# A change to a kernel

A Trainium2 kernel in Tile for eight cores. Each change is traced through the code before it is run; then its result is given, and at the end why.

## The inputs

From the reference program:

~~~python
kernel_name = 'mk_adaln_d1_jaxref_r8_351b4a'
~~~

The reference program's inputs, by name, type and shape, before any split over the cores:

~~~text
L0_attn_x: bfloat16 [4, 512, 128]
L0_attn_Wq: bfloat16 [128, 128]
L0_attn_bq: bfloat16 [128]
L0_attn_Wk: bfloat16 [128, 128]
L0_attn_bk: bfloat16 [128]
L0_attn_Wv: bfloat16 [128, 128]
L0_attn_bv: bfloat16 [128]
L0_attn_Wo: bfloat16 [128, 128]
L0_attn_bo: bfloat16 [128]
L0_attn_Wrf: bfloat16 [1, 16, 8, 64]
L0_ffn_Wqkv: bfloat16 [6, 128, 3072]
L0_ffn_q_scale: bfloat16 [6, 64]
L0_ffn_k_scale: bfloat16 [6, 64]
L0_ffn_Wo: bfloat16 [6, 1024, 128]
L0_ffn_ln_g: bfloat16 [6, 128]
L0_ffn_ln_b: bfloat16 [6, 128]
L0_ffn_W1: bfloat16 [6, 128, 682]
L0_ffn_b1: bfloat16 [6, 682]
L0_ffn_W2: bfloat16 [6, 341, 128]
L0_ffn_b2: bfloat16 [6, 128]
L0_c: bfloat16 [4, 128]
L0_wmod: bfloat16 [128, 768]
~~~

## The kernel

This version passes the check below. Parts that the changes do not touch are left out, as marked.

~~~python
import numpy as np
import concourse.bass as bass
import concourse.tile as tile
from concourse import mybir
F32 = mybir.dt.float32
BF16 = mybir.dt.bfloat16
ALU = mybir.AluOpType
ACT = mybir.ActivationFunctionType
L = 6
H = 16
T = 256
HB = 34
W = T + HB
NK = T + 33
NQ = T + 1
BLKS = [(0, 65), (65, 64), (129, 64), (193, 64)]
CK = [(0, 129), (129, 128)]
KB = 97
EPS_LN = 1e-5
INNER = 341
RG = [list(range(8))]
def input_shard_spec():
    b = ("core_a", "core_b")
    return {"L0_attn_x": (b, None, None), "L0_c": (b, None)}
def _tables():
    f = np.arange(32)
    h = 2.0 * f
    inv = 1.0 / 10000.0 ** (h / 64.0)
    sc = (h + 0.4 * 64) / (1.4 * 64)
    def tab(t, sign):
        t = np.asarray(t, np.float64)
        ang = t[None, :] * inv[:, None]
        s = sc[:, None] ** (sign * (t - 111.0)[None, :] / 16.0)
        r = np.stack([np.cos(ang) * s, -np.sin(ang) * s, np.sin(ang) * s], 1)
        return np.tile(r, (4, 1, 1))
    own = np.concatenate([tab(np.arange(256), 1), tab(np.arange(256), -1)], 1)
    halo = np.concatenate([tab(np.arange(-33, 1), -1), tab([-1, 0], 1)], 2)
    return np.concatenate([own.reshape(128, -1), halo.reshape(128, -1)], 1).astype(np.float32)
def _masks():
    m = np.full((2, 128, NQ), -1e30, np.float32)
    for half in range(2):
        for (q0, nq) in BLKS:
            for i in range(nq):
                for a in range(KB):
                    ok = i <= a <= i + 32
                    if half == 0 and q0 == 0 and i >= 1 and a < 33:
                        ok = False
                    if ok:
                        m[half, a, q0 + i] = 0.0
    return np.concatenate([m[:, :, 0:129], m[:, :, 0:129], m[:, :, 129:], m[:, :, 129:]], 2)
def _consts():
    c = {}
    c["ident"] = np.eye(128, dtype=np.float32)
    p = np.arange(128)[:, None]
    m = np.arange(128)[None, :]
    c["b32"] = (p // 32 == m // 32).astype(np.float32)
    c["den"] = np.ones((128, 64), np.float32)
    c["mean"] = np.full((128, 128), 1.0 / 128, np.float32)
    c["cen"] = (np.eye(128) - 1.0 / 128).astype(np.float32)
    bm = np.zeros((128, 16), np.float32)
    for p in range(128):
        bm[p, p // 8] = 1.0
    c["bmask"] = bm
    hm = np.zeros((128, 8, 128), np.float32)
    for cc in range(8):
        for p in range(128):
            hd = 2 * cc + p // 64
            hm[p, cc, hd * 8:hd * 8 + 8] = 1.0
    c["hmask"] = hm.reshape(128, 1024)
    bo = np.zeros((128, 128), np.float32)
    bo[:64, :64] = 1.0
    bo[64:, 64:] = 1.0
    c["bones"] = bo
    names = list(c)
    offs, cols = {}, 0
    for n in names:
        offs[n] = (cols, c[n].shape[1])
        cols += c[n].shape[1]
    return np.concatenate([c[n] for n in names], 1), offs
def kernel(tc, ins, outs):
    nc = tc.nc
# ... lines 82 to 84 left out
    with es:
        cp = es.enter_context(tc.tile_pool(name="cp", bufs=1))
        wk = es.enter_context(tc.tile_pool(name="wk", bufs=2))
        wk3 = es.enter_context(tc.tile_pool(name="wk3", bufs=3))
        ps = es.enter_context(tc.tile_pool(name="ps", bufs=1, space=bass.MemoryType.PSUM))
        def bankA():
            return ps.tile([128, 512], F32, name="bankA", bufs=2)
        def bankM():
            return ps.tile([128, 512], F32, name="bankM", bufs=1)
        def bankD():
            return ps.tile([128, 512], F32, name="bankD", bufs=1)
        def bankS():
            return ps.tile([128, 2, 512], F32, name="bankS", bufs=1)
        def bankO():
            return ps.tile([128, 512], F32, name="bankO", bufs=2)
        V = nc.vector
        class _Act:
            def __init__(self):
                self.pre = None
                self.seen = []
            def _dep(self, inst, to):
                tc.add_manual_dep(inst.ins, to.ins.name, mybir.DependencyInfo(mybir.DependencyClass.NoSync, mybir.DependencyReason.DATA), reason="function set order")
            def load(self, name):
                p = nc.scalar.preload_act_table_set(name)
                for i in self.seen:
                    self._dep(p, i)
                self.pre, self.seen = p, []
            def _run(self, i, func=None):
                if func in (ACT.Square, ACT.Identity, ACT.Copy):
                    return i
                if self.pre is not None:
                    self._dep(i, self.pre)
                self.seen.append(i)
                return i
            def activation(self, **kw):
                return self._run(nc.scalar.activation(**kw), kw["func"])
            def copy(self, **kw):
                return self._run(nc.scalar.copy(**kw), ACT.Copy)
        S = _Act()
        G = nc.gpsimd
        MM = nc.tensor.matmul
        pid = nc.partition_id()
        half = pid % 2
        slot = (pid // 2) * 2
        x4 = cp.tile([128, 4, 128], BF16, name="x4")
        x_d = ins["L0_attn_x"][0]
        nc.sync.dma_start(out=x4[:, 0:2, :], in_=x_d[bass.ds((1 - half) * 256, 256), :].rearrange("(j p) d -> p j d", p=128))
        nc.sync.dma_start(out=x4[:, 2:4, :], in_=x_d[bass.ds(half * 256, 256), :].rearrange("(j p) d -> p j d", p=128))
        cn, co = _consts()
        cst32 = cn.astype(np.float32)
        cdram = nc.inline_tensor(cst32)
        cbf = cp.tile([128, cn.shape[1]], BF16, name="cbf")
        nc.gpsimd.dma_start(out=cbf[:], in_=cdram[:, :])
        def C(n):
            o, w = co[n]
            return cbf[:, o:o + w]
        ident = C("ident")
        b32 = C("b32")
        den = C("den")
        hmask = C("hmask").rearrange("p (g m) -> p g m", g=8)
        def load(name, shape, ap, eng=None):
            t = cp.tile(shape, BF16, name=name)
            (eng or nc.sync).dma_start(out=t[:], in_=ap)
            return t
        wa = cp.tile([128, 4, 128], BF16, name="wa")
        for j, n in enumerate(("Wq", "Wk", "Wv", "Wo")):
# ... lines 151 to 154 left out
        rows4 = cp.tile([4, 128], BF16, name="rows4")
        for j, n in enumerate(("bq", "bk", "bv", "bo")):
            nc.scalar.dma_start(out=rows4[j:j + 1, :], in_=ins["L0_attn_" + n].rearrange("(o p) -> o p", o=1))
        bvrow = load("bvrow", [1, 128], ins["L0_attn_bv"].rearrange("(o p) -> o p", o=1), nc.scalar)
        md = nc.inline_tensor(_masks())
        mask = cp.tile([128, 2 * NQ], BF16, name="mask")
        nc.gpsimd.dma_start(out=mask[:], in_=md[bass.ds(half, 1), :, :].rearrange("o p q -> p (o q)"))
        fl = np.zeros((2, 128, 1), np.float32)
        fl[1] = 1.0
        fd = nc.inline_tensor(fl)
        flag = cp.tile([128, 1], F32, name="flag")
        nc.gpsimd.dma_start(out=flag[:], in_=fd[bass.ds(half, 1), :, :].rearrange("o p q -> p (o q)"))
        td = nc.inline_tensor(_tables())
        tabf = cp.tile([128, 6 * 256 + 3 * 36], F32, name="tabf")
# ... lines 169 to 171 left out
        r6 = cp.tile([6, 128 * 3 + 682], BF16, name="r6")
# ... lines 173 to 178 left out
        wqkv = cp.tile([128, L, 3072], BF16, name="wqkv")
        qs6 = cp.tile([6, 2, 64], BF16, name="qs6")
        for qk, n in enumerate(("q_scale", "k_scale")):
            nc.scalar.dma_start(out=qs6[:, qk, :], in_=ins["L0_ffn_" + n][:, :])
        wo = cp.tile([128, L, 8, 128], BF16, name="wo")
        w1 = cp.tile([128, L, 682], BF16, name="w1")
        w2 = cp.tile([128, L, 3, 128], BF16, name="w2")
# ... lines 186 to 191 left out
        Vz = [cp.tile([128, 4, 1024], BF16, name="Vz0")]
        epsc = cp.tile([128, 1], F32, name="epsc")
        V.memset(epsc[:], EPS_LN)
        tiny = cp.tile([128, 1], F32, name="tiny")
        V.memset(tiny[:], 1e-30)
        SET = "natural_log_exp_and_others"
        S.load(SET)
        th = cp.tile([128, 1], F32, name="th")
        S.activation(out=th[:], in_=cvec[:], func=ACT.Exp, scale=-1.0)
        th1 = cp.tile([128, 1], F32, name="th1")
        V.tensor_scalar(out=th1[:], in0=th[:], scalar1=1.0, scalar2=None, op0=ALU.add)
        th2 = cp.tile([128, 1], F32, name="th2")
        V.reciprocal(out=th2[:], in_=th1[:])
        sc_ = cp.tile([128, 1], BF16, name="sc_")
        V.tensor_tensor(out=sc_[:], in0=th2[:], in1=cvec[:], op=ALU.mult)
# ... lines 207 to 209 left out
        mod = cp.tile([128, 6], F32, name="mod")
        V.tensor_copy(out=mod[:], in_=mps[:, 0:6])
        modp = cp.tile([128, 6], F32, name="modp")
        V.tensor_scalar(out=modp[:], in0=mod[:], scalar1=1.0, scalar2=None, op0=ALU.add)
        gsg = cp.tile([128, 6], F32, name="gsg")
        V.tensor_scalar(out=gsg[:], in0=mod[:], scalar1=0.0, scalar2=2.0, op0=ALU.is_ge, op1=ALU.mult)
        gab = cp.tile([128, 6], F32, name="gab")
        V.scalar_tensor_tensor(out=gab[:], in0=mod[:], scalar=-1.0, in1=mod[:], op0=ALU.mult, op1=ALU.max)
        V.tensor_scalar(out=gab[:], in0=gab[:], scalar1=0.25, scalar2=None, op0=ALU.max)
        gg = cp.tile([128, 6], F32, name="gg")
        V.scalar_tensor_tensor(out=gg[:], in0=gsg[:], scalar=-1.0, in1=gab[:], op0=ALU.add, op1=ALU.mult)
# ... lines 221 to 224 left out
        col = 4
# ... lines 226 to 230 left out
        CH = [(0, 128), (128, 128), (256, 85)]
# ... lines 232 to 237 left out
        vec = cp.tile([128, col], F32, name="vec")
        b1c = place["b1", 0, 0]
        V.tensor_copy(out=vec[:, 0:b1c], in_=vps[:, 0:b1c])
        lnb16 = cp.tile([128, 6], BF16, name="lnb16")
        V.tensor_copy(out=lnb16[:], in_=vps[:, place["ln_b"]:place["ln_b"] + 6])
        b1s = cp.tile([128, 36], F32, name="b1s")
# ... lines 244 to 247 left out
        qr6 = cp.tile([6, 2, 2, 4, 32], BF16, name="qr6")
# ... lines 249 to 254 left out
        scal = cp.tile([128, L, 2, 2], F32, name="scal")
        V.tensor_copy(out=scal[:], in_=sps[:, 0:24].rearrange("p (k x l) -> p l k x", k=2, x=2))
        def vcol(key, l):
            return vec[:, place[key] + l: place[key] + l + 1]
        hT = cp.tile([128, 512], BF16, name="hT")
        xT = cp.tile([128, W], F32, name="xT")
        ph = bankA()
        px = bankA()
        for j in range(4):
            st = wk.tile([128, V.BN_STATS_DIM], F32, name="st")
            V.bn_stats(out=st[:], in_=x4[:, j, :])
            mv = wk.tile([128, V.BN_AGGR_DIM], F32, name="mv")
            V.bn_aggr(out=mv[:], in_=st[:])
            rs = wk.tile([128, 1], F32, name="rs")
            lg = wk.tile([128, 1], F32, name="lg")
            S.activation(out=lg[:], in_=mv[:, 1:2], func=ACT.Ln, bias=epsc[:])
            S.activation(out=rs[:], in_=lg[:], func=ACT.Exp, scale=-0.5)
            xn = wk.tile([128, 128], BF16, name="xn")
# ... lines 273 to 275 left out
        S.activation(out=hT[:], in_=ph[:], func=ACT.Identity, scale=ca, bias=sa)
        gbo = cp.tile([128, 1], F32, name="gbo")
        V.tensor_tensor(out=gbo[:], in0=vec[:, 3:4], in1=ga, op=ALU.mult)
        V.tensor_scalar(out=xT[:], in0=px[:, 222:512], scalar1=gbo[:], scalar2=None, op0=ALU.add)
# ... lines 280 to 282 left out
        wT = cp.tile([128, 4, 128], BF16, name="wT")
        V.tensor_copy(out=wT[:], in_=wps[:].rearrange("p (a b) -> p a b", a=4))
        big = wk.tile([128, 8192], BF16, name="big", bufs=1)
        wbd = big[:, 4096:5120].rearrange("p (a b) -> p a b", a=16)
        bmask = C("bmask")
        V.tensor_tensor(out=wbd, in0=wrf[:].unsqueeze(1).to_broadcast([128, 16, 64]),
                        in1=bmask.unsqueeze(2).to_broadcast([128, 16, 64]), op=ALU.mult)
        nhf = big[:, 5120:6144].rearrange("p (a b) -> p a b", a=16)
        V.tensor_scalar(out=nhf, in0=bmask.unsqueeze(2).to_broadcast([128, 16, 64]), scalar1=-0.5, scalar2=None, op0=ALU.mult)
# ... lines 292 to 295 left out
        kT = cp.tile([128, 512], BF16, name="kT")
        V.tensor_scalar(out=kT[:], in0=kps[:], scalar1=vec[:, 1:2], scalar2=None, op0=ALU.add)
        ksq = cp.tile([128, 512], BF16, name="ksq")
        S.activation(out=ksq[:], in_=kps[:], func=ACT.Square, bias=vec[:, 1:2])
        qps = bankA()
        MM(qps[:, 0:W], lhsT=wT[:, 0, :], rhs=hT[:, 222:512], start=True, stop=True)
        qT = cp.tile([128, W], BF16, name="qT")
        V.tensor_scalar(out=qT[:], in0=qps[:, 0:W], scalar1=vec[:, 0:1], scalar2=None, op0=ALU.add)
        va = cp.tile([128, 4, 129], BF16, name="va")
        V.memset(va[:, :, 128:129], 1.0)
        vp = bankA()
        onesr = cp.tile([1, 128], BF16, name="onesr")
        V.memset(onesr[:], 1.0)
        for j in range(4):
            MM(vp[:, j * 128:(j + 1) * 128], lhsT=hT[:, j * 128:(j + 1) * 128], rhs=wT[:, 2, :], start=True, stop=False)
            MM(vp[:, j * 128:(j + 1) * 128], lhsT=onesr[:], rhs=bvrow[:], start=False, stop=True)
        V.tensor_copy(out=va[:, :, 0:128], in_=vp[:].rearrange("p (a b) -> p a b", a=4))
        alpha = big[:, 0:4096].rearrange("p (a b) -> p a b", a=4)
        for j in range(4):
            for hh in range(2):
                lp = bankO()
                MM(lp[:], lhsT=kT[:, j * 128:(j + 1) * 128], rhs=wbf[:, hh * 512:(hh + 1) * 512], start=True, stop=False)
                MM(lp[:], lhsT=ksq[:, j * 128:(j + 1) * 128], rhs=nhff[:, hh * 512:(hh + 1) * 512], start=False, stop=True)
                S.activation(out=alpha[:, j, hh * 512:(hh + 1) * 512], in_=lp[:], func=ACT.Exp)
        D = cp.tile([128, 8], F32, name="D")
        Db = cp.tile([128, 8], BF16, name="Db")
        nbd = big[:, 6144:7168].rearrange("p (a b) -> p a b", a=8)
        dbd = big[:, 7168:8192].rearrange("p (a b) -> p a b", a=8)
        phi = wk.tile([128, 8, W], BF16, name="phi", tag="KR")
        for c in range(8):
            np_ = bankM()
            for j in range(4):
                MM(np_[:, 0:129], lhsT=alpha[:, j, c * 128:(c + 1) * 128], rhs=va[:, j, :], start=(j == 0), stop=(j == 3))
            V.tensor_tensor(out=nbd[:, c, :], in0=np_[:, 0:128], in1=hmask[:, c, :], op=ALU.mult)
            V.tensor_copy(out=D[:, c:c + 1], in_=np_[:, 128:129])
            pp = bankO()
            MM(pp[:, 0:W], lhsT=wbf[:, c * 128:(c + 1) * 128], rhs=qT[:], start=True, stop=True)
            S.activation(out=phi[:, c, :], in_=pp[:, 0:W], func=ACT.Exp)
        V.tensor_copy(out=Db[:], in_=D[:])
        zp = bankA()
        MM(zp[:, 0:8], lhsT=C("bones"), rhs=Db[:], start=True, stop=True)
        D2 = cp.tile([128, 8], F32, name="D2")
        V.scalar_tensor_tensor(out=D2[:], in0=zp[:, 0:8], scalar=1e-6, in1=D[:], op0=ALU.mult, op1=ALU.add)
        for c in range(8):
            V.tensor_scalar(out=dbd[:, c, :], in0=hmask[:, c, :], scalar1=D2[:, c:c + 1], scalar2=None, op0=ALU.mult)
        nm = bankO()
        for c in range(8):
            MM(nm[:, 0:W], lhsT=nbd[:, c, :], rhs=phi[:, c, :], start=(c == 0), stop=(c == 7))
        dn = bankO()
        for c in range(8):
            MM(dn[:, 0:W], lhsT=dbd[:, c, :], rhs=phi[:, c, :], start=(c == 0), stop=(c == 7))
        rdn = cp.tile([128, W], F32, name="rdn")
        V.reciprocal(out=rdn[:], in_=dn[:, 0:W])
        ctx = cp.tile([128, W], BF16, name="ctx")
        V.tensor_tensor(out=ctx[:], in0=nm[:, 0:W], in1=rdn[:], op=ALU.mult)
        op_ = bankA()
        MM(op_[:, 0:W], lhsT=wT[:, 3, :], rhs=ctx[:], start=True, stop=True)
        x1 = cp.tile([128, W], F32, name="x1")
        V.scalar_tensor_tensor(out=x1[:], in0=op_[:, 0:W], scalar=ga, in1=xT[:], op0=ALU.mult, op1=ALU.add)
        def lnorm(src, src_bf, n, out_fn):
            cps = bankM()
            MM(cps[:, 0:n], lhsT=C("cen"), rhs=src_bf, start=True, stop=True)
            mp = cps if n <= 128 else bankA()
            MM(mp[:, 512 - n:512], lhsT=C("mean"), rhs=src_bf, start=True, stop=True)
            sq = wk.tile([128, W], BF16, name="sqln")
            S.activation(out=sq[:, 0:n], in_=cps[:, 0:n], func=ACT.Square)
            xc = wk.tile([128, W], F32, name="xc", bufs=1)
            V.tensor_tensor(out=xc[:, 0:n], in0=src, in1=mp[:, 512 - n:512], op=ALU.subtract)
            MM(cps[:, 0:n], lhsT=C("mean"), rhs=sq[:, 0:n], start=True, stop=True)
            S.activation(out=cps[:, 0:n], in_=cps[:, 0:n], func=ACT.Ln, bias=epsc[:])
            rstd = wk.tile([128, W], F32, name="rstd", bufs=1)
            S.activation(out=rstd[:, 0:n], in_=cps[:, 0:n], func=ACT.Exp, scale=-0.5)
            out_fn(xc[:, 0:n], rstd[:, 0:n])
        x1b = cp.tile([128, W], BF16, name="x1b")
        G.tensor_copy(out=x1b[:], in_=x1[:])
        ysh = cp.tile([128, T + 1], F32, name="ysh")
        ysb = wk.tile([128, W], BF16, name="ysb")
        V.memset(ysh[0:64, T:T + 1], 0.0)
        def fin0(xc, rstd):
            t_ = wk.tile([128, W], F32, name="t_", bufs=1)
            V.scalar_tensor_tensor(out=t_[:], in0=xc, scalar=cb, in1=rstd, op0=ALU.mult, op1=ALU.mult)
            V.tensor_scalar(out=t_[:], in0=t_[:], scalar1=sb, scalar2=None, op0=ALU.add)
            V.tensor_scalar(out=t_[:, 0:HB], in0=t_[:, 0:HB], scalar1=flag[:], scalar2=None, op0=ALU.mult)
            V.tensor_copy(out=ysh[0:64, 0:T], in_=t_[0:64, HB:W])
            V.tensor_copy(out=ysh[64:128, 0:T + 1], in_=t_[64:128, HB - 1:W])
            G.tensor_copy(out=ysb[0:64, 0:W - 1], in_=t_[0:64, 1:W])
            G.tensor_copy(out=ysb[64:128, :], in_=t_[64:128, :])
            V.memset(ysb[0:64, W - 1:W], 0.0)
        lnorm(x1[:], x1b[:], W, fin0)
        b1f = cp.tile([128, 36], F32, name="b1f")
# ... lines 386 to 396 left out
        GSET = "gelu_and_others"
        Vz.append(cp.tile([128, 4, 1024], BF16, name="Vz1"))
        st = [dict() for _ in range(L + 1)]
        st[0]["ysb"] = ysb
        finc = cp.tile([128, 1], F32, name="finc")
        def prep(l):
            E = V if l == 0 else G
            wp = wk.tile([128, 2, 4, 2, 128], BF16, name="wp")
            tl = wk.tile([128, 2, 4, 256], BF16, name="tl")
            th_ = wk.tile([128, 4, 36], BF16, name="th_")
# ... lines 407 to 420 left out
            d["KR"] = wk.tile([128, 4, 2, NK], BF16, name="KR", tag="KR")
            d["QR"] = wk.tile([128, 4, 2, NQ], BF16, name="QR")
        TC = [(1, 127), (128, 128)]
        def QK(l, c, gp, qk):
            d = st[l]
            t0, n = TC[c]
            pa = bankA()
            pv = pa[:].rearrange("p (x t) -> p x t", x=2)[:, :, 0:2 * n]
            for gi in range(2):
                for X in range(2):
                    MM(pv[:, X, gi * n:(gi + 1) * n], lhsT=d["wp"][:, qk, gp * 2 + gi, X, :], rhs=d["ysb"][:, 33 + t0:33 + t0 + n], start=True, stop=True)
            sq = wk3.tile([128, 2, 256], BF16, name="sq")
            S.activation(out=sq[:, :, 0:2 * n], in_=pv, func=ACT.Square)
            nps = bankM()
            nv = nps[:, 0:2 * n]
            for X in range(2):
                MM(nv, lhsT=b32, rhs=sq[:, X, 0:2 * n], start=(X == 0), stop=(X == 1))
            S.activation(out=nv, in_=nv, func=ACT.Ln, bias=tiny[:])
            rr = wk.tile([128, 256], BF16, name="rr")
            S.activation(out=rr[:, 0:2 * n], in_=nv, func=ACT.Exp, scale=-0.5)
            qn = wk3.tile([128, 2, 256], BF16, name="qn")
            p1 = wk3.tile([128, 2, 256], BF16, name="p1")
            p2 = wk3.tile([128, 2, 256], BF16, name="p2")
            def v4(t):
                return t[:, :, 0:2 * n].rearrange("p x (g t) -> p x g t", g=2)
            dst = d["KR"][:, gp * 2:gp * 2 + 2, :, 33 + t0:33 + t0 + n] if qk else d["QR"][:, gp * 2:gp * 2 + 2, :, 1 + t0:1 + t0 + n]
            V.scalar_tensor_tensor(out=qn[:, :, 0:2 * n], in0=rr[:, 0:2 * n].unsqueeze(1).to_broadcast([128, 2, 2 * n]), scalar=1e12, in1=pv, op0=ALU.min, op1=ALU.mult)
            tb = d["tl"][:, qk, :, t0:t0 + n]
            (G if (qk == 1) else V).tensor_tensor(out=v4(p1), in0=v4(qn), in1=tb[:, 0:2, :].unsqueeze(2).to_broadcast([128, 2, 2, n]), op=ALU.mult)
            V.tensor_tensor(out=v4(p2), in0=v4(qn[:, ::-1, :]), in1=tb[:, 2:4, :].unsqueeze(2).to_broadcast([128, 2, 2, n]), op=ALU.mult)
            V.tensor_tensor(out=dst.rearrange("p g x t -> p x g t"), in0=v4(p1), in1=v4(p2), op=ALU.add)
        def VV(l, b, hh, eng):
            q0, nq = BLKS[b]
            kb = nq + 32
            pv = bankA()
            MM(pv[0:kb, :], lhsT=st[l]["ysb"][:, q0:q0 + kb], rhs=wqkv[:, l, 2048 + hh * 512:2048 + (hh + 1) * 512], start=True, stop=True)
            dst = Vz[l % 2][0:kb, b, hh * 512:(hh + 1) * 512]
            src = pv[0:kb, :]
            if eng:
                V.tensor_copy(out=dst, in_=src)
            else:
                S.copy(out=dst, in_=src)
        def HL(l):
            d = st[l]
            yb = d["ysb"]
            ph_ = bankA()
            for c in range(8):
                MM(ph_[:, c * 36:c * 36 + 34], lhsT=d["wp"][:, 1, c // 2, c % 2, :], rhs=yb[:, 0:34], start=True, stop=True)
                MM(ph_[:, c * 36 + 34:c * 36 + 36], lhsT=d["wp"][:, 0, c // 2, c % 2, :], rhs=yb[:, 32:34], start=True, stop=True)
            pv = ph_[:, 0:288].rearrange("p (g x t) -> p g x t", g=4, x=2)
            sqh = wk.tile([128, 4, 2, 36], BF16, name="sqh")
            S.activation(out=sqh[:], in_=pv, func=ACT.Square)
            nph = bankM()
            nv = nph[:, 0:144].rearrange("p (g t) -> p g t", g=4)
            for X in range(2):
                MM(nv, lhsT=b32, rhs=sqh[:, :, X, :], start=(X == 0), stop=(X == 1))
            lnh = wk.tile([128, 4, 36], F32, name="lnh")
            S.activation(out=lnh[:], in_=nv, func=ACT.Ln, bias=tiny[:])
            rh = wk.tile([128, 4, 36], BF16, name="rh")
            S.activation(out=rh[:], in_=lnh[:], func=ACT.Exp, scale=-0.5)
            kh = wk.tile([128, 4, 2, 36], BF16, name="kh")
            for X in range(2):
                V.scalar_tensor_tensor(out=kh[:, :, X, :], in0=rh[:], scalar=1e12, in1=pv[:, :, X, :], op0=ALU.min, op1=ALU.mult)
            h1 = wk.tile([128, 4, 2, 36], BF16, name="h1")
            h2 = wk.tile([128, 4, 2, 36], BF16, name="h2")
            V.tensor_tensor(out=h1[:], in0=kh[:], in1=d["th"][:, 0:2, :].unsqueeze(1).to_broadcast([128, 4, 2, 36]), op=ALU.mult)
            V.tensor_tensor(out=h2[:], in0=kh[:, :, ::-1, :], in1=d["th"][:, 2:4, :].unsqueeze(1).to_broadcast([128, 4, 2, 36]), op=ALU.mult)
            V.tensor_tensor(out=d["KR"][:, :, :, 0:34], in0=h1[:, :, :, 0:34], in1=h2[:, :, :, 0:34], op=ALU.add)
            V.tensor_tensor(out=d["QR"][:, :, :, 0:2], in0=h1[:, :, :, 34:36], in1=h2[:, :, :, 34:36], op=ALU.add)
        def AS(l, c, u):
            d = st[l]
            qc, n = CK[c]
            sp = bankS()
            for e in range(2):
                for m0, mn in ((0, 64), (64, KB - 64)):
                    MM(sp[m0:m0 + mn, e, 0:2 * n], lhsT=ident[0:KB, m0:m0 + mn], rhs=mask[0:KB, 2 * qc:2 * qc + 2 * n], start=True, stop=False, skip_group_check=True, tile_position=(0, m0))
            gp, pr = u // 2, u % 2
            for gi in range(2):
                for b in (2 * c, 2 * c + 1):
                    q0, nq = BLKS[b]
                    kb = nq + 32
                    for X in range(2):
                        for e in range(2):
                            hp = 2 * pr + e
                            ps_ = slice(hp * 32, hp * 32 + 32)
                            o_ = gi * n + q0 - qc
                            MM(sp[0:kb, e, o_:o_ + nq], lhsT=d["KR"][ps_, gp * 2 + gi, X, q0:q0 + kb], rhs=d["QR"][ps_, gp * 2 + gi, X, q0:q0 + nq],
                               start=False, stop=(X == 1), skip_group_check=True, tile_position=(hp * 32, 0))
            pt = wk3.tile([128, 2, 258], BF16, name="pt")
            S.activation(out=pt[0:KB, :, 0:2 * n], in_=sp[0:KB, :, 0:2 * n], func=ACT.Exp, scale=8.0)
            d["pt", c, u] = pt
        def AR(l, c, u):
            d = st[l]
            qc, n = CK[c]
            pt = d.pop(("pt", c, u))
            gp, pr = u // 2, u % 2
            if u == 0:
                d["on", c] = wk.tile([128, 8, 129], BF16, name="on")
            dps = bankD()
            for e in range(2):
                MM(dps[e * 64:e * 64 + 64, 0:2 * n], lhsT=den[0:KB, :], rhs=pt[0:KB, e, 0:2 * n], start=True, stop=True, tile_position=(0, e * 64))
            ob = bankO()
            for gi in range(2):
                for b in (2 * c, 2 * c + 1):
                    q0, nq = BLKS[b]
                    kb = nq + 32
                    o_ = gi * n + q0 - qc
                    for e in range(2):
                        hd = (gp * 2 + gi) * 4 + pr * 2 + e
                        MM(ob[e * 64:e * 64 + 64, o_:o_ + nq], lhsT=Vz[l % 2][0:kb, b, hd * 64:hd * 64 + 64], rhs=pt[0:kb, e, o_:o_ + nq], start=True, stop=True, tile_position=(0, e * 64))
            ld = dps
            S.activation(out=dps[:, 0:2 * n], in_=dps[:, 0:2 * n], func=ACT.Ln)
            rd = wk.tile([128, 258], BF16, name="rd")
            S.activation(out=rd[:, 0:2 * n], in_=ld[:, 0:2 * n], func=ACT.Exp, scale=-1.0)
            V.tensor_tensor(out=d["on", c][:, gp * 4 + pr:gp * 4 + pr + 3:2, 0:n], in0=ob[:, 0:2 * n].rearrange("p (r t) -> p r t", r=2),
                            in1=rd[:, 0:2 * n].rearrange("p (r t) -> p r t", r=2), op=ALU.mult)
        def FFa(l, c):
            d = st[l]
            qc, n = CK[c]
            t0 = c * 128
            on = d["on", c]
            ap_ = bankO()
            for k in range(8):
                MM(ap_[:, 0:n], lhsT=wo[:, l, k, :], rhs=on[:, k, 0:n], start=(k == 0), stop=(k == 7))
            o_ = 1 - c
            V.tensor_tensor(out=ysh[64:128, t0 + 1:t0 + 129], in0=ap_[64:128, o_:o_ + 128], in1=ysh[64:128, t0 + 1:t0 + 129], op=ALU.add)
            V.tensor_tensor(out=ysh[0:64, t0:t0 + 128], in0=ap_[0:64, o_:o_ + 128], in1=ysh[0:64, t0:t0 + 128], op=ALU.add)
            if c == 0:
                V.scalar_tensor_tensor(out=ysh[64:128, 0:1], in0=ap_[64:128, 0:1], scalar=flag[64:128], in1=ysh[64:128, 0:1], op0=ALU.mult, op1=ALU.add)
            y2 = wk.tile([128, 128], BF16, name="y2")
            V.tensor_copy(out=y2[:], in_=ysh[:, t0:t0 + 128])
            xh = wk.tile([128, 128], BF16, name="xhf")
            d["xh", c] = xh
            def fin1(xc, rstd):
                V.scalar_tensor_tensor(out=xh[:], in0=xc, scalar=vcol("ln_g", l), in1=rstd, op0=ALU.mult, op1=ALU.mult)
            lnorm(ysh[:, t0:t0 + 128], y2[:], 128, fin1)
        def FFb(l, c):
            d = st[l]
            t0 = c * 128
            xh = d["xh", c]
            S.load(GSET)
            pg = bankA()
            pa = bankO()
            for ci, (c0, cw) in enumerate(CH):
                MM(pg[0:cw, ci * 128:(ci + 1) * 128], lhsT=w1[:, l, INNER + c0:INNER + c0 + cw], rhs=xh[:], start=True, stop=True)
            for ci, (c0, cw) in enumerate(CH):
                MM(pa[0:cw, ci * 128:(ci + 1) * 128], lhsT=w1[:, l, c0:c0 + cw], rhs=xh[:], start=True, stop=True)
            ags = []
            for ci, (c0, cw) in enumerate(CH):
                ge = wk3.tile([128, 128], F32, name="ge")
                S.activation(out=ge[0:cw, :], in_=pg[0:cw, ci * 128:(ci + 1) * 128], func=ACT.Gelu, bias=b1f[0:cw, l * 6 + 3 + ci:l * 6 + 4 + ci])
                ag = wk3.tile([128, 128], BF16, name="ag")
                V.scalar_tensor_tensor(out=ag[0:cw, :], in0=pa[0:cw, ci * 128:(ci + 1) * 128], scalar=b1f[0:cw, l * 6 + ci:l * 6 + 1 + ci], in1=ge[0:cw, :], op0=ALU.add, op1=ALU.mult)
                ags.append(ag)
            fin = pa[:, 384:512]
            for ci, (c0, cw) in enumerate(CH):
                MM(fin, lhsT=w2[0:cw, l, ci, :], rhs=ags[ci][0:cw, :], start=(ci == 0), stop=(ci == 2))
            if l < L - 1 or c == 0:
                S.load(SET)
            b2c = vcol("b2", l)
            if c == 0:
                V.scalar_tensor_tensor(out=ysh[64:128, 1:128], in0=fin[64:128, 0:127], scalar=b2c[64:128], in1=ysh[64:128, 1:128], op0=ALU.add, op1=ALU.add)
                V.tensor_scalar(out=finc[64:128], in0=fin[64:128, 127:128], scalar1=b2c[64:128], scalar2=None, op0=ALU.add)
            else:
                V.scalar_tensor_tensor(out=ysh[64:128, 129:257], in0=fin[64:128, :], scalar=b2c[64:128], in1=ysh[64:128, 129:257], op0=ALU.add, op1=ALU.add)
                V.tensor_tensor(out=ysh[64:128, 128:129], in0=finc[64:128], in1=ysh[64:128, 128:129], op=ALU.add)
            V.scalar_tensor_tensor(out=ysh[0:64, t0:t0 + 128], in0=fin[0:64, :], scalar=b2c[0:64], in1=ysh[0:64, t0:t0 + 128], op0=ALU.add, op1=ALU.add)
            if l == L - 1:
                return
            if c == 0:
                st[l + 1]["ysb"] = wk.tile([128, W], BF16, name="ysb")
            yb = st[l + 1]["ysb"]
            if c == 0:
                V.tensor_copy(out=yb[:, 34:161], in_=ysh[:, 1:128])
                G.tensor_copy(out=yb[0:64, 33:34], in_=ysh[0:64, 0:1])
            else:
                V.tensor_copy(out=yb[:, 161:290], in_=ysh[:, 128:257])
                hr = wk.tile([128, 8, 34], BF16, name="hr")
                with tc.collective(replica_groups=RG, shared_outs=[hr[:]], sems=1) as cc:
                    (recv,) = cc.sems
                    inc = cc.remote_dma_broadcast_einops(hr[:], yb[:, 256:290], remote_sem=recv, repeat="R p f -> S p R f")
                    cc.wait_inc(recv, inc, acquire=[hr[:]])
                hsl = hr[:, bass.ds(slot, 1), :].rearrange("p o f -> p (o f)")
                G.tensor_scalar(out=yb[:, 0:33], in0=hsl[:, 0:33], scalar1=flag[:], scalar2=None, op0=ALU.mult)
                G.tensor_scalar(out=yb[64:128, 33:34], in0=hsl[64:128, 33:34], scalar1=flag[64:128], scalar2=None, op0=ALU.mult)
                G.tensor_copy(out=ysh[64:128, 0:1], in_=yb[64:128, 33:34])
        prep(0)
        for l in range(L):
            if l == 0:
                for gp in range(2):
                    QK(l, 0, gp, 1)
                    QK(l, 0, gp, 0)
            if l + 1 < L:
                prep(l + 1)
            VV(l, 1, 0, 0)
            VV(l, 1, 1, 1)
            QK(l, 1, 0, 1)
            QK(l, 1, 0, 0)
            HL(l)
            VV(l, 0, 0, 0)
            VV(l, 0, 1, 1)
            AS(l, 0, 0)
            QK(l, 1, 1, 1)
            AS(l, 0, 1)
            AR(l, 0, 0)
            QK(l, 1, 1, 0)
            AS(l, 0, 2)
            AR(l, 0, 1)
            VV(l, 2, 0, 0)
            VV(l, 2, 1, 1)
            AS(l, 0, 3)
            AR(l, 0, 2)
            VV(l, 3, 0, 0)
            VV(l, 3, 1, 1)
            AS(l, 1, 0)
            AR(l, 0, 3)
            AS(l, 1, 1)
            AR(l, 1, 0)
            FFa(l, 0)
            AS(l, 1, 2)
            AR(l, 1, 1)
            FFb(l, 0)
            if l + 1 < L:
                QK(l + 1, 0, 0, 1)
            AS(l, 1, 3)
            AR(l, 1, 2)
            if l + 1 < L:
                QK(l + 1, 0, 0, 0)
            AR(l, 1, 3)
            FFa(l, 1)
            if l + 1 < L:
                QK(l + 1, 0, 1, 1)
# ... lines 653 to 655 left out
        yf = cp.tile([128, T], F32, name="yf")
        V.tensor_copy(out=yf[64:128], in_=ysh[64:128, 1:T + 1])
        G.tensor_copy(out=yf[0:64], in_=ysh[0:64, 0:T])
        xo = cp.tile([128, T], BF16, name="xo")
        V.scalar_tensor_tensor(out=xo[:], in0=yf[:], scalar=gb, in1=x1[:, HB:W], op0=ALU.mult, op1=ALU.add)
        tp = bankA()
        for j in range(2):
            MM(tp[:, j * 128:(j + 1) * 128], lhsT=xo[:, j * 128:(j + 1) * 128], rhs=ident, start=True, stop=True)
        mine = cp.tile([128, 256], BF16, name="mine")
        V.tensor_copy(out=mine[:], in_=tp[:, 0:256])
        every = wk.tile([128, 8, 256], BF16, name="every", tag="KR")
# ... lines 667 to 673 left out
~~~

## The check

Each version is built for the chip and then run in the instruction-level simulator with its race detector on. The run must end, and the outputs must be finite and agree with the reference within bounds. A version can fail by a data race, a semaphore race, a deadlock, NaN or inf, wrong values, a read of memory that it has not written, or a refusal by the build. The simulator fills memory that was never written with NaN and refuses most reads of bytes that still belong to an earlier tile. Tile gives a tile its slot at its first write; tiles of one tag take their slots in the order in which the code first writes them, while other ready work may be reordered; a deadlock over slots is found when the kernel is built. The race detector takes semaphore waits and drains, with what follows from them, as order. Queue order serves between TensorE's matmuls and transposes, except in the row-tile case below; on another engine it does not order a compute instruction's write after an earlier compute instruction's read, whatever the distance. It also counts as data races, when nothing orders them, two engines on one PSUM bank and 32-partition quadrant, reads included; two matmuls from different row tiles of one tiling mode into one bank and quadrant; and two Pool instructions in which different Q7 cores both read or both write the same 16 partitions, the cores being counted from each operand's start partition. A wait on an engine's compute instruction covers its earlier compute instructions. Most reads of SBUF or PSUM bytes last written under another tensor's name are refused, padding included.

## Change 1, to the kernel above

~~~diff
--- before.py
+++ after.py
@@ -13,9 +13,6 @@
 W = T + HB
 NK = T + 33
 NQ = T + 1
-BLKS = [(0, 65), (65, 64), (129, 64), (193, 64)]
-CK = [(0, 129), (129, 128)]
-KB = 97
 EPS_LN = 1e-5
 INNER = 341
 RG = [list(range(8))]
@@ -37,24 +34,22 @@
     halo = np.concatenate([tab(np.arange(-33, 1), -1), tab([-1, 0], 1)], 2)
     return np.concatenate([own.reshape(128, -1), halo.reshape(128, -1)], 1).astype(np.float32)
 def _masks():
-    m = np.full((2, 128, NQ), -1e30, np.float32)
-    for half in range(2):
-        for (q0, nq) in BLKS:
-            for i in range(nq):
-                for a in range(KB):
-                    ok = i <= a <= i + 32
-                    if half == 0 and q0 == 0 and i >= 1 and a < 33:
-                        ok = False
-                    if ok:
-                        m[half, a, q0 + i] = 0.0
-    return np.concatenate([m[:, :, 0:129], m[:, :, 0:129], m[:, :, 129:], m[:, :, 129:]], 2)
+    m = np.zeros((2, 32, 128), np.float32)
+    i = np.arange(32)[:, None]
+    a = np.arange(64)[None, :]
+    m[:, :, 0:64] = np.where((a >= i) & (a <= i + 32), 0.0, -1e30)
+    m[0, 0, 64:96] = -1e30
+    return np.tile(m, (1, 4, 1))
 def _consts():
     c = {}
     c["ident"] = np.eye(128, dtype=np.float32)
     p = np.arange(128)[:, None]
     m = np.arange(128)[None, :]
     c["b32"] = (p // 32 == m // 32).astype(np.float32)
-    c["den"] = np.ones((128, 64), np.float32)
+    c["den"] = np.ones((128, 128), np.float32)
+    col = np.arange(260)[None, :]
+    c["ti"] = ((col < 256) & (col % 32 == p % 32)).astype(np.float32)
+    c["te"] = ((col < 256) & (col % 64 < 32) & (p % 32 == 0)).astype(np.float32)
     c["mean"] = np.full((128, 128), 1.0 / 128, np.float32)
     c["cen"] = (np.eye(128) - 1.0 / 128).astype(np.float32)
     bm = np.zeros((128, 16), np.float32)
@@ -90,13 +85,14 @@
         def bankA():
             return ps.tile([128, 512], F32, name="bankA", bufs=2)
         def bankM():
-            return ps.tile([128, 512], F32, name="bankM", bufs=1)
-        def bankD():
-            return ps.tile([128, 512], F32, name="bankD", bufs=1)
+            return ps.tile([128, 512], F32, name="bankM", bufs=2)
         def bankS():
             return ps.tile([128, 2, 512], F32, name="bankS", bufs=1)
+        def bankO2():
+            return ps.tile([128, 2, 512], F32, name="bankO", bufs=1)
         def bankO():
-            return ps.tile([128, 512], F32, name="bankO", bufs=2)
+            t = ps.tile([128, 2, 512], F32, name="bankO", bufs=1)
+            return t[:, 0, :]
         V = nc.vector
         class _Act:
             def __init__(self):
@@ -141,6 +137,7 @@
         ident = C("ident")
         b32 = C("b32")
         den = C("den")
+        ti, te = C("ti"), C("te")
         hmask = C("hmask").rearrange("p (g m) -> p g m", g=8)
         def load(name, shape, ap, eng=None):
             t = cp.tile(shape, BF16, name=name)
@@ -157,7 +154,7 @@
             nc.scalar.dma_start(out=rows4[j:j + 1, :], in_=ins["L0_attn_" + n].rearrange("(o p) -> o p", o=1))
         bvrow = load("bvrow", [1, 128], ins["L0_attn_bv"].rearrange("(o p) -> o p", o=1), nc.scalar)
         md = nc.inline_tensor(_masks())
-        mask = cp.tile([128, 2 * NQ], BF16, name="mask")
+        mask = cp.tile([128, 128], BF16, name="mask")
         nc.gpsimd.dma_start(out=mask[:], in_=md[bass.ds(half, 1), :, :].rearrange("o p q -> p (o q)"))
         fl = np.zeros((2, 128, 1), np.float32)
         fl[1] = 1.0
@@ -450,16 +447,16 @@
             V.tensor_tensor(out=v4(p2), in0=v4(qn[:, ::-1, :]), in1=tb[:, 2:4, :].unsqueeze(2).to_broadcast([128, 2, 2, n]), op=ALU.mult)
             V.tensor_tensor(out=dst.rearrange("p g x t -> p x g t"), in0=v4(p1), in1=v4(p2), op=ALU.add)
         def VV(l, b, hh, eng):
-            q0, nq = BLKS[b]
-            kb = nq + 32
             pv = bankA()
-            MM(pv[0:kb, :], lhsT=st[l]["ysb"][:, q0:q0 + kb], rhs=wqkv[:, l, 2048 + hh * 512:2048 + (hh + 1) * 512], start=True, stop=True)
-            dst = Vz[l % 2][0:kb, b, hh * 512:(hh + 1) * 512]
-            src = pv[0:kb, :]
+            for par in range(2):
+                k0 = 1 + 32 * (2 * b + par)
+                MM(pv[par * 64:par * 64 + 64, :], lhsT=st[l]["ysb"][:, k0:k0 + 64], rhs=wqkv[:, l, 2048 + hh * 512:2048 + (hh + 1) * 512],
+                   start=True, stop=True, tile_position=(0, par * 64))
+            dst = Vz[l % 2][:, b, hh * 512:(hh + 1) * 512]
             if eng:
-                V.tensor_copy(out=dst, in_=src)
+                V.tensor_copy(out=dst, in_=pv[:])
             else:
-                S.copy(out=dst, in_=src)
+                S.copy(out=dst, in_=pv[:])
         def HL(l):
             d = st[l]
             yb = d["ysb"]
@@ -487,66 +484,101 @@
             V.tensor_tensor(out=h2[:], in0=kh[:, :, ::-1, :], in1=d["th"][:, 2:4, :].unsqueeze(1).to_broadcast([128, 4, 2, 36]), op=ALU.mult)
             V.tensor_tensor(out=d["KR"][:, :, :, 0:34], in0=h1[:, :, :, 0:34], in1=h2[:, :, :, 0:34], op=ALU.add)
             V.tensor_tensor(out=d["QR"][:, :, :, 0:2], in0=h1[:, :, :, 34:36], in1=h2[:, :, :, 34:36], op=ALU.add)
-        def AS(l, c, u):
-            d = st[l]
-            qc, n = CK[c]
+        def AS(l, c, pr):
+            d = st[l]
+            n = 260 - 4 * c
             sp = bankS()
-            for e in range(2):
-                for m0, mn in ((0, 64), (64, KB - 64)):
-                    MM(sp[m0:m0 + mn, e, 0:2 * n], lhsT=ident[0:KB, m0:m0 + mn], rhs=mask[0:KB, 2 * qc:2 * qc + 2 * n], start=True, stop=False, skip_group_check=True, tile_position=(0, m0))
-            gp, pr = u // 2, u % 2
-            for gi in range(2):
-                for b in (2 * c, 2 * c + 1):
-                    q0, nq = BLKS[b]
-                    kb = nq + 32
+            for par in range(2):
+                for e in range(2):
+                    r = slice((2 * pr + e) * 32, (2 * pr + e) * 32 + 32)
+                    MM(sp[par * 64:par * 64 + 64, e, 0:n], lhsT=mask[r, 0:64], rhs=ti[r, 0:n], start=True, stop=False, skip_group_check=True,
+                       tile_position=((2 * pr + e) * 32, par * 64))
+            if c == 0:
+                for e in range(2):
+                    r = slice((2 * pr + e) * 32, (2 * pr + e) * 32 + 32)
+                    MM(sp[0:64, e, 0:n], lhsT=mask[r, 64:128], rhs=te[r, 0:n], start=False, stop=False, skip_group_check=True, tile_position=((2 * pr + e) * 32, 0))
+            for g in range(4):
+                for j in range(2):
+                    for X in range(2):
+                        for par in range(2):
+                            for e in range(2):
+                                hp = 2 * pr + e
+                                r = slice(hp * 32, hp * 32 + 32)
+                                t0 = c * 128 + j * 64 + par * 32
+                                MM(sp[par * 64:par * 64 + 64, e, g * 64 + j * 32:g * 64 + j * 32 + 32], lhsT=d["KR"][r, g, X, 1 + t0:65 + t0],
+                                   rhs=d["QR"][r, g, X, 1 + t0:33 + t0], start=False, stop=(X == 1), skip_group_check=True, tile_position=(hp * 32, par * 64))
+                if c == 0:
                     for X in range(2):
                         for e in range(2):
                             hp = 2 * pr + e
-                            ps_ = slice(hp * 32, hp * 32 + 32)
-                            o_ = gi * n + q0 - qc
-                            MM(sp[0:kb, e, o_:o_ + nq], lhsT=d["KR"][ps_, gp * 2 + gi, X, q0:q0 + kb], rhs=d["QR"][ps_, gp * 2 + gi, X, q0:q0 + nq],
+                            r = slice(hp * 32, hp * 32 + 32)
+                            MM(sp[0:33, e, 256 + g:257 + g], lhsT=d["KR"][r, g, X, 0:33], rhs=d["QR"][r, g, X, 0:1],
                                start=False, stop=(X == 1), skip_group_check=True, tile_position=(hp * 32, 0))
-            pt = wk3.tile([128, 2, 258], BF16, name="pt")
-            S.activation(out=pt[0:KB, :, 0:2 * n], in_=sp[0:KB, :, 0:2 * n], func=ACT.Exp, scale=8.0)
-            d["pt", c, u] = pt
-        def AR(l, c, u):
-            d = st[l]
-            qc, n = CK[c]
-            pt = d.pop(("pt", c, u))
-            gp, pr = u // 2, u % 2
-            if u == 0:
+            pt = wk3.tile([128, 2, 260], BF16, name="pt")
+            S.activation(out=pt[:, :, 0:n], in_=sp[:, :, 0:n], func=ACT.Exp, scale=8.0)
+            d["pt", c, pr] = pt
+        def AR(l, c, pr):
+            d = st[l]
+            pt = d["pt", c, pr]
+            if pr == 0:
                 d["on", c] = wk.tile([128, 8, 129], BF16, name="on")
-            dps = bankD()
-            for e in range(2):
-                MM(dps[e * 64:e * 64 + 64, 0:2 * n], lhsT=den[0:KB, :], rhs=pt[0:KB, e, 0:2 * n], start=True, stop=True, tile_position=(0, e * 64))
-            ob = bankO()
-            for gi in range(2):
-                for b in (2 * c, 2 * c + 1):
-                    q0, nq = BLKS[b]
-                    kb = nq + 32
-                    o_ = gi * n + q0 - qc
-                    for e in range(2):
-                        hd = (gp * 2 + gi) * 4 + pr * 2 + e
-                        MM(ob[e * 64:e * 64 + 64, o_:o_ + nq], lhsT=Vz[l % 2][0:kb, b, hd * 64:hd * 64 + 64], rhs=pt[0:kb, e, o_:o_ + nq], start=True, stop=True, tile_position=(0, e * 64))
-            ld = dps
-            S.activation(out=dps[:, 0:2 * n], in_=dps[:, 0:2 * n], func=ACT.Ln)
-            rd = wk.tile([128, 258], BF16, name="rd")
-            S.activation(out=rd[:, 0:2 * n], in_=ld[:, 0:2 * n], func=ACT.Exp, scale=-1.0)
-            V.tensor_tensor(out=d["on", c][:, gp * 4 + pr:gp * 4 + pr + 3:2, 0:n], in0=ob[:, 0:2 * n].rearrange("p (r t) -> p r t", r=2),
-                            in1=rd[:, 0:2 * n].rearrange("p (r t) -> p r t", r=2), op=ALU.mult)
+            ob = bankO2()
+            for par in range(2):
+                for e in range(2):
+                    MM(ob[e * 64:e * 64 + 64, par, 256:512], lhsT=den[par * 64:par * 64 + 64, 0:64], rhs=pt[par * 64:par * 64 + 64, e, 0:256],
+                       start=True, stop=True, tile_position=(par * 64, e * 64))
+            for g in range(4):
+                for j in range(2):
+                    for par in range(2):
+                        for e in range(2):
+                            hd = g * 4 + pr * 2 + e
+                            cs = slice(g * 64 + j * 32, g * 64 + j * 32 + 32)
+                            MM(ob[e * 64:e * 64 + 64, par, cs], lhsT=Vz[l % 2][par * 64:par * 64 + 64, 2 * c + j, hd * 64:hd * 64 + 64],
+                               rhs=pt[par * 64:par * 64 + 64, e, cs], start=True, stop=True, tile_position=(par * 64, e * 64))
+            S.activation(out=ob[:, :, 256:512], in_=ob[:, :, 256:512], func=ACT.Ln)
+            rd = wk.tile([128, 2, 256], BF16, name="rd")
+            S.activation(out=rd[:], in_=ob[:, :, 256:512], func=ACT.Exp, scale=-1.0)
+            for par in range(2):
+                V.tensor_tensor(out=d["on", c][:, pr:8:2, 0:128].rearrange("p g (j r t) -> p g j r t", j=2, r=2)[:, :, :, par, :],
+                                in0=ob[:, par, 0:256].rearrange("p (g j t) -> p g j t", g=4, j=2),
+                                in1=rd[:, par, :].rearrange("p (g j t) -> p g j t", g=4, j=2), op=ALU.mult)
+        def QM(l):
+            d = st[l]
+            qb = bankM()
+            MM(qb[0:33, 0:128], lhsT=d["ysb"][:, 0:33], rhs=ident, start=True, stop=True)
+            yt = wk.tile([128, 128], BF16, name="yt")
+            V.tensor_copy(out=yt[0:33, :], in_=qb[0:33, 0:128])
+            for pr in range(2):
+                pq = d["pt", 0, pr][0:33, :, 256:260]
+                o_ = pr * 8
+                MM(qb[:, 128 + o_:136 + o_].rearrange("p (e g) -> p e g", e=2), lhsT=den[0:33, :], rhs=pq, start=True, stop=True)
+                MM(qb[:, 160 + o_:168 + o_].rearrange("p (e g) -> p e g", e=2), lhsT=yt[0:33, :], rhs=pq, start=True, stop=True)
+            S.activation(out=qb[:, 128:144], in_=qb[:, 128:144], func=ACT.Ln)
+            rq = wk.tile([128, 16], F32, name="rq")
+            S.activation(out=rq[:], in_=qb[:, 128:144], func=ACT.Exp, scale=-1.0)
+            zn = wk.tile([128, 16], BF16, name="zn")
+            V.tensor_tensor(out=zn[:], in0=qb[:, 160:176], in1=rq[:], op=ALU.mult)
+            for pr in range(2):
+                for e in range(2):
+                    for g in range(4):
+                        hd = g * 4 + pr * 2 + e
+                        i = pr * 8 + e * 4 + g
+                        MM(qb[e * 64:e * 64 + 64, 192 + g * 2 + pr:193 + g * 2 + pr], lhsT=wqkv[:, l, 2048 + hd * 64:2048 + hd * 64 + 64], rhs=zn[:, i:i + 1],
+                           start=True, stop=True, tile_position=(0, e * 64))
+            V.tensor_copy(out=d["on", 0][:, :, 128], in_=qb[:, 192:200])
         def FFa(l, c):
             d = st[l]
-            qc, n = CK[c]
+            n = 129 - c
             t0 = c * 128
             on = d["on", c]
-            ap_ = bankO()
+            ap_ = bankM()
             for k in range(8):
                 MM(ap_[:, 0:n], lhsT=wo[:, l, k, :], rhs=on[:, k, 0:n], start=(k == 0), stop=(k == 7))
-            o_ = 1 - c
+            o_ = 0
             V.tensor_tensor(out=ysh[64:128, t0 + 1:t0 + 129], in0=ap_[64:128, o_:o_ + 128], in1=ysh[64:128, t0 + 1:t0 + 129], op=ALU.add)
             V.tensor_tensor(out=ysh[0:64, t0:t0 + 128], in0=ap_[0:64, o_:o_ + 128], in1=ysh[0:64, t0:t0 + 128], op=ALU.add)
             if c == 0:
-                V.scalar_tensor_tensor(out=ysh[64:128, 0:1], in0=ap_[64:128, 0:1], scalar=flag[64:128], in1=ysh[64:128, 0:1], op0=ALU.mult, op1=ALU.add)
+                V.scalar_tensor_tensor(out=ysh[64:128, 0:1], in0=ap_[64:128, 128:129], scalar=flag[64:128], in1=ysh[64:128, 0:1], op0=ALU.mult, op1=ALU.add)
             y2 = wk.tile([128, 128], BF16, name="y2")
             V.tensor_copy(out=y2[:], in_=ysh[:, t0:t0 + 128])
             xh = wk.tile([128, 128], BF16, name="xhf")
@@ -560,7 +592,7 @@
             xh = d["xh", c]
             S.load(GSET)
             pg = bankA()
-            pa = bankO()
+            pa = bankA()
             for ci, (c0, cw) in enumerate(CH):
                 MM(pg[0:cw, ci * 128:(ci + 1) * 128], lhsT=w1[:, l, INNER + c0:INNER + c0 + cw], rhs=xh[:], start=True, stop=True)
             for ci, (c0, cw) in enumerate(CH):
@@ -621,32 +653,25 @@
             VV(l, 0, 1, 1)
             AS(l, 0, 0)
             QK(l, 1, 1, 1)
+            AR(l, 0, 0)
             AS(l, 0, 1)
-            AR(l, 0, 0)
             QK(l, 1, 1, 0)
-            AS(l, 0, 2)
+            VV(l, 2, 0, 0)
             AR(l, 0, 1)
-            VV(l, 2, 0, 0)
+            QM(l)
             VV(l, 2, 1, 1)
-            AS(l, 0, 3)
-            AR(l, 0, 2)
             VV(l, 3, 0, 0)
             VV(l, 3, 1, 1)
             AS(l, 1, 0)
-            AR(l, 0, 3)
+            FFa(l, 0)
+            AR(l, 1, 0)
             AS(l, 1, 1)
-            AR(l, 1, 0)
-            FFa(l, 0)
-            AS(l, 1, 2)
-            AR(l, 1, 1)
             FFb(l, 0)
             if l + 1 < L:
                 QK(l + 1, 0, 0, 1)
-            AS(l, 1, 3)
-            AR(l, 1, 2)
+            AR(l, 1, 1)
             if l + 1 < L:
                 QK(l + 1, 0, 0, 0)
-            AR(l, 1, 3)
             FFa(l, 1)
             if l + 1 < L:
                 QK(l + 1, 0, 1, 1)
~~~

### Trace

1. The diff in order.
 - Constants: `BLKS`, `CK`, `KB` go.
 - `_masks` becomes [2, 32, 128] tiled to 128 columns; the tile `mask` shrinks from 514 to 128 columns.
 - `_consts`: `den` widens to 128, `ti` and `te` of 260 columns each are added.
 - PSUM makers: `bankM` goes to bufs=2, `bankD` goes, `bankO2` is new, and `bankO` becomes `t[:, 0, :]` of a [128, 2, 512] tile with bufs=1 under the same name.
 - `VV` writes two 64-partition halves per bank.
 - `AS` and `AR` take `pr` and use 32-query blocks.
 - `QM` is new, on `bankM`, with `yt`, `rq`, `zn`.
 - `FFa` uses `bankM`; `FFb` takes `pa` from `bankA`.
 - The layer loop is reordered.

2. PSUM space. `bankA` is 2 x 1 bank, `bankM` 2 x 1, `bankS` 1 x 2, `bankO` 1 x 2: 8 banks of 8. It fits exactly. In SBUF, `cbf` gains 64 + 520 columns (1168 bytes), `mask` loses 772 bytes, `rd` gains about 1 KB over two buffers, and `yt`, `rq`, `zn` add about 0.7 KB. The growth is small and the full total cannot be formed, since some tiles are unseen.

3. `AS`, row tiles. Does one bank see two row tiles? For pr=1, e=0: r = 64:96, the mask matmul goes to bank e=0 at `tile_position=((2 * pr + e) * 32, par * 64)` = (64, 0) and (64, 64). The score matmuls use hp=2, position (64, par*64), also bank 0. For e=1 it is row 96, bank 1. One row tile per bank, so queue order suffices there.

4. `AS`, bits and bounds. The start matmuls cover quadrants 0-1 (par=0) and 2-3 (par=1) over columns 0:n, so the later start=False matmuls add onto set bits. Last trip: c=1, j=1, par=1 gives t0=224, KR columns 225:289 with NK=289, QR columns 225:257 with NQ=257. First trip: t0=0, KR 1:65, QR 1:33. All in range. Columns 256:260 at c=0 get zero from `ti` on every partition, so the Exp over all 128 partitions reads written bytes; the q0 scores cover rows 0:33.

5. Mask values. `mask[r, 0:64]` is [i, a] and `ti` selects i = col % 32, so sp[a, col] = m[i, a]: zero for i <= a <= i+32. Query at position 1+t0+i sees keys 1+t0+i to 33+t0+i; in the old code query q0+i saw keys q0+i to q0+i+32. With q0 = 1+t0 these agree. For half 0, the old rule blanked a < 33 in block 0 for i >= 1, that is key index < 33; in the new numbering these are a < 32 of block t0=0. `m[0, 0, 64:96] = -1e30` with `te` selecting row p % 32 == 0 and columns col % 64 < 32, par=0, adds -1e30 to rows 0:32. That also reaches j=1 columns if they matched: col % 64 in 32:64 is j=1, which is excluded. Values agree.

6. `VV`. b=3, par=1: k0 = 225, columns 225:289 of a 290-column `ysb`. The two halves write different column tiles of one bank, with all 128 rows contracted, so there is no row-tile conflict. `Vz` is now written on all 128 partitions before `AR` reads them.

7. `AR`. Row tile par*64 goes to bank `par` only: den to columns 256:512, values to 0:256. Each matmul is a single start/stop, so a clear of bits loses nothing. The Ln and Exp touch the same tile that PE wrote, and the Vector multiply needs `rd`; Tile orders accesses within one PSUM tile. The output view `pr:8:2` with (j r t) = 2 x 2 x 32 puts query j*64+par*32+t in its place, matching `t0`.

8. `QM`. `pq` covers 33 keys, and the denominators and `yt` products go to columns 128:144 and 160:176; values land at 192:200 with index g*2+pr, matching `pr:8:2` in `on`. `yt[0:33]` is written before use. `FFa` reads column 128 of `on` for the extra query, moved consistently with `ap_[64:128, 128:129]`. At c=1, n=128 with `o_ = 0`, in range.

9. `FFa` and `FFb` slots. `ap_` and the `cps` of `lnorm` both come from `bankM`, with 2 slots, and `ap_` ends before the normalisation. `pg` and `pa` in `FFb` are two live `bankA` tiles out of 2; neither needs a third to finish. `pt` has 3 slots: (0,0) and (0,1) live until `QM`, (1,0) takes the third, and (1,1) follows after `QM`. These close.

10. `bankO` in the parts the diff leaves alone. With one slot, does any code hold two live `bankO` tiles? `lp` in the alpha loop: one matmul pair, one Exp, then done. `pp` likewise, alternating with `np_` on `bankM`. Then:
 `nm = bankO()` with eight matmuls, `dn = bankO()` with eight matmuls, `V.reciprocal(out=rdn[:], in_=dn[:, 0:W])`, and `V.tensor_tensor(out=ctx[:], in0=nm[:, 0:W], in1=rdn[:], op=ALU.mult)`.
 Under bufs=2 these were two slots. No hunk lies between the `mask` load and `VV`, so these lines stand as printed.

11. Following it. The first matmul into `nm` takes the only `bankO` slot. The first matmul into `dn` must have that slot, which is free only once every accessor of `nm` is done. The last accessor of `nm` is the `ctx` multiply. That needs `rdn`, which needs the reciprocal of `dn`, which needs the matmuls into `dn`. The cycle is closed. Both tiles are [128, 2, 512] under name "bankO", and returning `t[:, 0, :]` does not split the tile: bank 1 of it stays unused but belongs to `nm`. First writes of one tag follow code order, so no reordering can help.

12. Does a refusal come sooner? The new matmul operands start at partitions 0/32/64/96 and the tile positions match them; the Vector multiplies take one PSUM input; the PSUM writes by ScalarE are F32. Nothing printed is illegal at tracing. The left-out lines, `prep` partly among them, are not judged.

13. Weighing. The attention rewrite traces consistently; the fault lies in the prologue, where two simultaneously live tiles share a tag cut to one slot. It is met on every schedule, when slots are assigned during the build, before any simulation. The forecast is a deadlock over the `bankO` slot between `nm` and `dn`.

Verdict before the run: it deadlocks (chance of passing: 3 in 100).

### Result

The version deadlocked.

~~~text
concourse.bass_interp.DeadlockException: Deadlock detected!
Tile bankS_960 (needed by I-961, InstMatmult from kernel.py::494) is waiting for a slot of tag 'bankS' (without tag= or offset=, a tile's tag is its name) of pool 'ps' (bufs=1); all of that tag's slots are held by bankS_808.
Tile wp_1586 (needed by I-1589, InstTensorCopy from kernel.py::406) is waiting for a slot of tag 'wp' (without tag= or offset=, a tile's tag is its name) of pool 'wk' (bufs=2); all of that tag's slots are held by wp_603, wp_700.
Tile tl_1587 (needed by I-1593, InstTensorTensor from kernel.py::411) is waiting for a slot of tag 'tl' (without tag= or offset=, a tile's tag is its name) of pool 'wk' (bufs=2); all of that tag's slots are held by tl_604, tl_701.
Tile th__1588 (needed by I-1595, InstTensorTensor from kernel.py::414) is waiting for a slot of tag 'th_' (without tag= or offset=, a tile's tag is its name) of pool 'wk' (bufs=2); all of that tag's slots are held by th__605, th__702.
Tile bankO_479 (needed by I-480, InstMatmult from kernel.py::343) is waiting for a slot of tag 'bankO' (without tag= or offset=, a tile's tag is its name) of pool 'ps' (bufs=1); all of that tag's slots are held by bankO_470.
If the tiles on a line above must be live at the same time, raise bufs= for their tag or give some of them another tag.
Core 0, ins I-481, InstMatmult from kernel.py::343 deadlocked waiting for instruction I-480, InstMatmult from kernel.py::343 to start in instruction I-481
Core 0, ins I-482, InstMatmult from kernel.py::343 deadlocked waiting for instruction I-481, InstMatmult from kernel.py::343 to start in instruction I-482
Core 0, ins I-489, InstReciprocal from kernel.py::345 deadlocked waiting for instruction I-487, InstMatmult from kernel.py::343 to complete in instruction I-489
Core 0, ins I-491, InstTensorTensor from kernel.py::347 deadlocked waiting for instruction I-489, InstReciprocal from kernel.py::345 to complete in instruction I-491
[cut]
~~~

## Trying a fix

Step 11 found this fault: the message's line for `bankO_479` at kernel.py::343, waiting on `bankO_470` with bufs=1, is `dn` waiting for `nm`; I-489 is the reciprocal and I-491 the `ctx` multiply. `dn` needs another bank; `bankM`, raised to two, is idle then. The excerpt is cut.

~~~diff
--- before.py
+++ after.py
@@ -339,5 +339,5 @@
         for c in range(8):
             MM(nm[:, 0:W], lhsT=nbd[:, c, :], rhs=phi[:, c, :], start=(c == 0), stop=(c == 7))
-        dn = bankO()
+        dn = bankM()
         for c in range(8):
             MM(dn[:, 0:W], lhsT=dbd[:, c, :], rhs=phi[:, c, :], start=(c == 0), stop=(c == 7))
~~~

`nm` keeps the `bankO` slot and `dn` takes one of two `bankM` slots, so both can live until the `ctx` multiply, and PSUM stays at 8 banks. The `np_` tiles are finished by then, and `lnorm` comes later. The waits on `bankS`, `wp`, `tl` and `th_` look like followers, since the printed layer code closes its slots. The new risk is a race or wrong value in the rewritten attention, never yet simulated, or something in left-out lines. Chance of passing: 77 in 100.

The patched version passed the check.

The run confirms that moving `dn` to `bankM` removes the cycle and that the rewritten attention then passes in the simulator; the patched version was not run on a chip. The patch cures the fault: `nm` and `dn` are in different tags, so `dn` can be written and read while `nm` waits for the `ctx` multiply. It adds no order between them and keeps the whole change. The second bank of the `nm` tile stays unused, as before.

## Why change 1 failed

A slot is held until every access of its tile is done. The rule shows in the message and in Tile's release scheme, where each tile's release depends on all its accessors. Before the change, `bufs=2` gave `nm` and `dn` a slot each. The build stops while the instructions are being ordered, so no program exists and nothing reaches a chip.

The trace in hindsight. Steps 10 and 11 decided it: they looked at callers of `bankO` that the diff left alone.

Step 1 has one false phrase, "tiled to 128 columns": `np.tile(m, (1, 4, 1))` repeats the 32 rows four times to 128 partitions, and the 128 columns were already there. Step 5 did not depend on it.

The first result shows that tracing refused nothing, as forecast in step 12, but says nothing of the values in steps 4 to 8, because that version was not run. The patched version was run in the simulator and passed, which agrees with those steps and with the slots of step 9. Step 2 rested in part on unseen tiles and gave no full SBUF total; the pass agrees with its view that the growth fits.

To carry over. When a change lowers `bufs` of a tag or merges two slots into one larger tile, list every caller of that tag, unchanged prologue code included, and look for a place that needs more of its tiles alive together than the tag has slots.
